# A change to a kernel

A Trainium2 kernel in raw Bass for eight cores. Each change is traced through the code before it is run; then its result is given, and at the end why.

## The inputs

The reference program's inputs, by name, type and shape, before any split over the cores:

~~~text
L0_attn_x: float32 [8, 2048, 1024]
L0_attn_in_proj_w: float32 [3088, 1024]
L0_attn_conv_w: float32 [3072, 1, 4]
L0_attn_conv_b: float32 [3072]
L0_attn_w_base: float32 [16]
L0_attn_out_proj_w: float32 [1024, 1024]
L0_ffn_w_gate: float32 [8, 1024]
L0_ffn_w_in: float32 [8, 4096, 1024]
L0_ffn_w_out: float32 [8, 1024, 4096]
L1_attn_Wqkv: float32 [1024, 3072]
L1_attn_bqkv: float32 [3072]
L1_attn_Wout: float32 [1024, 1024]
L1_attn_bout: float32 [1024]
L1_ffn_U1: float32 [1024, 256]
L1_ffn_V1: float32 [256, 4096]
L1_ffn_b1: float32 [4096]
L1_ffn_U2: float32 [4096, 256]
L1_ffn_V2: float32 [256, 1024]
L1_ffn_b2: float32 [1024]
~~~

## The kernel

This version passes the check below. Parts that the changes do not touch are left out, as marked.

~~~python
import math
import contextlib
import numpy as np
import ml_dtypes
import concourse.bass as bass
import concourse.mybir as mybir
from concourse.bass_utils import run_bass_kernel_spmd
F32 = mybir.dt.float32
BF16 = mybir.dt.bfloat16
AF = mybir.ActivationFunctionType
ALU = mybir.AluOpType
AX = mybir.AxisListType
BF = ml_dtypes.bfloat16
NCORES = 8
T = 2048
D = 1024
NT = T // 128
ND = D // 128
NPAIR = 8
KB = 1024
TW = 3968
def alibi_slopes(n_heads=16):
    def pow2(n):
        start = 2 ** (-(2 ** -(math.log2(n) - 3)))
        return [start ** i for i in range(n)]
    assert math.log2(n_heads).is_integer()
    return np.asarray(pow2(n_heads), dtype=np.float32)
# ... lines 28 to 39 left out
    sl = alibi_slopes(16).reshape(8, 1, 2, 1).astype(np.float64)
    c["toep"] = np.exp(-sl * dist[None, :, None, :]).astype(BF)
    return c
CONST_SPECS = {
# ... lines 44 to 52 left out
EARLY = ("ident", "identf", "tri", "hblk", "dsel", "hsel", "hselT")
WEIGHT_SPECS = {
# ... lines 55 to 74 left out
class Prog:
    ARENA_BYTES = 207 * KB
    def __init__(self, nc):
        self.nc = nc
        arena = nc.alloc_sbuf_tensor("arena", [128, self.ARENA_BYTES], mybir.dt.uint8)
        self.base = nc.lookup_mloc(arena).addr
    def sb_at(self, name, shape, dtype, off):
        size = int(np.prod(shape[1:])) * (2 if dtype == BF16 else 4)
        assert off % 4 == 0 and off + size <= self.ARENA_BYTES, (name, off, size)
        return self.nc.alloc_sbuf_tensor_at(name, shape, dtype, offset=self.base + off)
class Region:
    def __init__(self, P, off, size):
        self.P = P
        self.off = off
        self.end = off + size
    def __call__(self, name, shape, dtype):
        self.off = (self.off + 31) // 32 * 32
        h = self.P.sb_at(name, shape, dtype, self.off)
        self.off += int(np.prod(shape[1:])) * (2 if dtype == BF16 else 4)
        assert self.off <= self.end, (name, self.off, self.end)
        return h
def prep_units(q):
    units = []
    for u in range(12):
        units.append(("ip", q, u))
        if u >= 1:
            units.append(("cv", q, u - 1))
        if u - 1 == 2 and q > 0:
            units.append(("tO", q, 0))
        if u - 1 == 4 and q > 0:
            units.append(("tO", q, 1))
        if u - 1 == 6:
            units.append(("tI", q, 0))
        if u - 1 == 8:
            units.append(("tI", q, 1))
    units.append(("cv", q, 11))
    if q == 0:
        units.append(("tO", q, 0))
        units.append(("tO", q, 1))
    return units
UNIT_COST = {"ip": 8.0, "cv": 4.0, "tO": 2.5, "tI": 2.5, "tY": 2.5}
# ... lines 116 to 129 left out
FILL = fill_table()
def unit_counts():
    order = prep_units(0) + [u for hp in range(NPAIR) for st in FILL[hp] for u in st]
    order.append(("tY", NPAIR - 1, 1))
    ring, bank = {}, {}
    for u in order:
        if u[0] in ("ip", "cv"):
            ring[u] = len(ring)
        else:
            bank[u] = len(bank)
    return ring, bank
RING, TBANK = unit_counts()
def expert_order():
    seq = []
    for e in range(8):
        for v in range(64):
            if e >= 1 and v == 3:
                seq += [("a", e - 1, tt) for tt in range(NT)]
            seq.append(("p", e, v))
    return seq + [("a", 7, tt) for tt in range(NT)]
EXPERTS = expert_order()
def attention_steps():
    slopes = alibi_slopes(16)
    steps = []
    for p in range(NPAIR):
        for qc in range(4):
            for kt in range(16):
                gap = max(0, kt * 128 - (qc * 512 + 511), qc * 512 - (kt * 128 + 127))
                if slopes[2 * p + 1] * gap < 200.0:
                    steps.append((p, qc, kt))
    return steps
STEPS = attention_steps()
NSTEP = len(STEPS)
U_FIRST = {}
U_LAST = {}
# ... lines 165 to 167 left out
QKV_UNITS = (("q", 0), ("k", 0), ("k", 1), ("v", 0), ("v", 1), ("k", 2), ("t", 0), ("k", 3),
             ("v", 2), ("v", 3), ("q", 1), ("t", 1), ("q", 2), ("q", 3))
def qkv_index(p, kind, b):
    return p * len(QKV_UNITS) + QKV_UNITS.index((kind, b))
def qkv_fill():
    table = [[] for _ in range(NSTEP)]
    for p in range(NPAIR - 1):
        lo, hi = U_FIRST[4 * p], U_LAST[4 * p + 3] + 1
        pieces = [(p + 1, kind, b, k) for kind, b in QKV_UNITS for k in range(4)]
        ends = [U_FIRST[4 * p + qc] + 3 for qc in range(4)]
        shares = [i for i in range(lo, hi - 2) for _ in range(4 if i in ends else 1)]
        for n, piece in enumerate(pieces):
            table[shares[n * len(shares) // len(pieces)]].append(piece)
    return table
QKV_FILL = qkv_fill()
# ... lines 183 to 201 left out
FFN_AUX, AUXI = ffn_aux()
R_STEP = {min(U_LAST[u] + 9, U_LAST[u + 1] + 1): u for u in range(31)}
def build_program():
    nc = bass.Bass("TRN2", target_bir_lowering=False)
    x_h = nc.dram_tensor("x", [T, D], F32, kind="ExternalInput").ap()
    out_h = nc.dram_tensor("out", [T, D], F32, kind="ExternalOutput").ap()
    C = {}
    for name, (shape, dt) in CONST_SPECS.items():
        C[name] = nc.dram_tensor(name, shape, dt, kind="ExternalInput").ap()
    W = {}
    for name, shape in WEIGHT_SPECS.items():
        W[name] = nc.dram_tensor(name, shape, F32, kind="ExternalInput").ap()
    den_dram = nc.dram_tensor("den", [32, 2, 512], F32, kind="Internal").ap()
    inv_dram = nc.dram_tensor("inv", [32, 2, 512], F32, kind="Internal").ap()
    spill = nc.dram_tensor("spill", [128, NT, 1024], F32, kind="Internal").ap()
    x_tiles = x_h.rearrange("(a p) d -> p a d", p=128)
    with contextlib.ExitStack() as stack:
        P = Prog(nc)
        XR, LN, CO, DY = 0, 64 * KB, 96 * KB, 105 * KB
        CH, WACC, WEV = DY, DY + 64 * KB, DY + 96 * KB
        xres = P.sb_at("xres", [128, NT, 1024], F32, XR)
        lnT = P.sb_at("lnT", [128, ND, T], BF16, LN)
        co = Region(P, CO, 9 * KB)
        ident = co("ident", [128, 128], BF16)
        identf = co("identf", [128, 128], F32)
        tri = co("tri", [128, 128], BF16)
        hblk = co("hblk", [128, 128], BF16)
        bn6 = co("bn6", [128, NT, 2, 6], F32)
        mv = co("mv", [128, NT, 2], F32)
        ve = co("ve", [128, NT], F32)
        sd = co("sd", [128, NT], F32)
        rstd = co("rstd", [128, NT], F32)
        cw = co("cw", [128, 24, 4], F32)
        cb = co("cb", [128, 24], F32)
        wbase = co("wbase", [128, 1], F32)
        bqkv = co("bqkv", [128, 24], F32)
        b1 = co("b1", [128, 32], F32)
        wA = co("wA", [128, 8, 16], BF16)
        wgT = co("wgT", [128, 8, 8], BF16)
        rbd = co("rbd", [128, 2, 128], BF16)
        tab_off = co.off
        tabs = co("tabs", [128, 4, 16, 16], F32)
        gt = Region(P, (tab_off + 31) // 32 * 32, 4 * KB)
        mo_lg = gt("mo_lg", [128, 16, 8], F32)
        mo_g1 = gt("mo_g1", [128, 16, 8], F32)
# ... lines 247 to 265 left out
        YT = P.sb_at("YT", [128, 8, T], BF16, WACC)
        pro = Region(P, WACC, 32 * KB)
        xs = pro("xs", [128, 6, 1024], F32)
        ln_tm = pro("ln_tm", [128, 2, 1024], BF16)
        ln_tm1 = P.sb_at("ln_tm1", [128, 2, 1024], BF16, WEV + 2 * KB)
        dc = Region(P, CH, 32 * KB)
        dsel = dc("dsel", [128, 8], F32)
# ... lines 273 to 303 left out
        wacc = P.sb_at("wacc", [128, 8, 1024], F32, WACC)
        ln_tm2 = P.sb_at("ln_tm2", [128, 2, 1024], BF16, WACC)
        pR = nc.alloc_psum_tensor("pR", [128, 1024], F32)
        pG = nc.alloc_psum_tensor("pG", [128, 1024], F32)
        pY = nc.alloc_psum_tensor("pY", [128, 1024], F32)
        pT = nc.alloc_psum_tensor("pT", [128, 512], F32)
        pS = nc.alloc_psum_tensor("pS", [128, 512], F32)
        pTb = pT[:, :].bitcast(BF16)
        pSb = pS[:, :].bitcast(BF16)
        tbank = [pTb, pSb]
        acc = [pY, pR, pG]
        def sem(name):
            return stack.enter_context(nc.semaphore(name))
        c_ld, w_ld, wa_ld, opw_ld = sem("c_ld"), sem("w_ld"), sem("wa_ld"), sem("opw_ld")
        xs_ld = [sem("xs_ld%d" % i) for i in range(6)]
        ipw_ld = [sem("ipw_ld%d" % i) for i in range(4)]
        xr_ld = [sem("xr_ld%d" % i) for i in range(4)]
        ch_ld = [sem("ch_ld%d" % i) for i in range(3)]
        l_st = [sem("l_st%d" % i) for i in range(4)]
        l_sq = [sem("l_sq%d" % i) for i in range(4)]
        l_nm = [sem("l_nm%d" % i) for i in range(4)]
        l_tp = [sem("l_tp%d" % i) for i in range(4)]
        l_te = [sem("l_te%d" % i) for i in range(4)]
        wp_mm, dec_pe, dec_dve, dec_act = (sem("wp_mm"), sem("dec_pe"), sem("dec_dve"),
                                           sem("dec_act"))
        zero_set, dg_set = sem("zero_set"), sem("dg_set")
        r_mm, r_ev, t_mm, t_ev = sem("r_mm"), sem("r_ev"), sem("t_mm"), sem("t_ev")
        g_mm, g_mk, g_off = sem("g_mm"), sem("g_mk"), sem("g_off")
        s_mm, s_cp = sem("s_mm"), sem("s_cp")
        y_mm, y_rd, y_tm = sem("y_mm"), sem("y_rd"), sem("y_tm")
        o_mm, o_res = sem("o_mm"), sem("o_res")
        p_mm, p_act, p_dve = sem("p_mm"), sem("p_act"), sem("p_dve")
        lg_mm, g_dd, g_q = sem("lg_mm"), sem("g_dd"), sem("g_q")
        a_mm, a_ev = sem("a_mm"), sem("a_ev")
        N_RING, N_TB = len(RING), len(TBANK)
        CT = (16, 8, 0)
        DVE_W, DVE_E, DVE_CUM, DVE_E2, DVE_D, DVE_ND, DVE_AB, DVE_TED, DVE_TAB = range(1, 10)
        PE_W, PE_AL, PE_BC, PE_ND, PE_NB, PE_TED, PE_TAB = range(1, 8)
        ACT_X, ACT_EB = 1, 2
        def dve_stats(dve, n, i, src):
            dve.bn_stats(bn6[:, i, 0, :], src[:, 0:512])
            dve.bn_stats(bn6[:, i, 1, :], src[:, 512:1024])
            dve.drain()
            dve.bn_aggr(mv[:, i, :], bn6[:, i].rearrange("p a b -> p (a b)"))
            dve.drain()
            ins = dve.tensor_scalar_add(ve[:, i:i + 1], mv[:, i, 1:2], 1e-5)
            if i % 2 == 1:
                ins.then_inc(l_st[n], 1)
        def act_root(act, n, g):
            act.wait_ge(l_st[n], g + 1)
            act.activation(sd[:, 2 * g:2 * g + 2], ve[:, 2 * g:2 * g + 2],
                           AF.Sqrt).then_inc(l_sq[n], 1)
        def dve_normalise(dve, n, g, src, dst):
            dve.wait_ge(l_sq[n], g + 1)
            dve.reciprocal(rstd[:, 2 * g:2 * g + 2], sd[:, 2 * g:2 * g + 2])
            dve.drain()
            for i in (2 * g, 2 * g + 1):
                if i >= 2:
                    dve.wait_ge(l_tp[n], i - 1)
                dve.tensor_scalar(dst[:, i % 2, :], src(i), mv[:, i, 0:1], rstd[:, i:i + 1],
                                  ALU.subtract, ALU.mult).then_inc(l_nm[n], 1)
        def pe_transpose_ln(pe, n, i, src):
            pe.wait_ge(l_nm[n], i + 1)
            if i >= 2:
                pe.wait_ge(l_te[n], i - 1)
            for k in range(ND):
                ins = pe.transpose(tbank[i % 2][:, k * 128:(k + 1) * 128],
                                   src[:, i % 2, k * 128:(k + 1) * 128], ident[:])
            ins.then_inc(l_tp[n], 1)
        def act_evac_ln(act, n, i):
            act.wait_ge(l_tp[n], i + 1)
            act.activation(lnT[:, :, i * 128:(i + 1) * 128],
                           tbank[i % 2].rearrange("p (a b) -> p a b", a=ND),
                           AF.Identity).then_inc(l_te[n], 1)
        def pe_unit(pe, unit):
            kind, q, u = unit
            if kind in ("ip", "cv"):
                r = RING[unit]
                ps = pR[:, (r % 2) * 512:(r % 2) * 512 + 512]
                if r >= 2:
                    pe.wait_ge(r_ev, r - 1)
                j, b = divmod(u, 4)
                m = q * 3 + j
                if kind == "ip":
                    pe.wait_ge(ipw_ld[m % 4], 16 * (m // 4 + 1))
                    for dt in range(ND):
                        ins = pe.matmul(ps, ipw[:, m % 4, dt, :],
                                        lnT[:, dt, b * 512:(b + 1) * 512],
                                        start=(dt == 0), stop=(dt == ND - 1))
                else:
                    pe.wait_ge(dg_set, m + 1)
                    for k in range(4):
                        ins = pe.matmul(ps, dg[:, m % 2, k, :],
                                        xraw[:, m % 2, b * 512 + k:b * 512 + k + 512],
                                        start=(k == 0), stop=(k == 3))
                ins.then_inc(r_mm, 1)
                return
            n = TBANK[unit]
            if n >= 1:
                pe.wait_ge(t_ev, n)
            if kind == "tO":
                pe.wait_ge(r_ev, RING[("cv", q, 2 * u + 1)] + 1)
                src, lo = xcO[:, :], u * 1024
            elif kind == "tI":
                pe.wait_ge(r_ev, RING[("cv", q, 4 + 2 * u + 1)] + 1)
                src, lo = xcI[:, q % 2, :], u * 1024
            else:
                pe.wait_ge(y_tm, q * 4 + 2 * u + 2)
                src, lo = Ytm[:].rearrange("p a b -> p (a b)"), u * 1024
            for k in range(8):
                ins = pe.transpose(pTb[:, k * 128:(k + 1) * 128],
                                   src[:, lo + k * 128:lo + (k + 1) * 128], ident[:])
            ins.then_inc(t_mm, 1)
        def act_unit(act, unit):
            kind, q, u = unit
            if kind in ("ip", "cv"):
                r = RING[unit]
                ps = pR[:, (r % 2) * 512:(r % 2) * 512 + 512]
                j, b = divmod(u, 4)
                m = q * 3 + j
                act.wait_ge(r_mm, r + 1)
                if kind == "ip":
                    act.activation(xraw[:, m % 2, 3 + b * 512:3 + b * 512 + 512], ps,
                                   AF.Identity).then_inc(r_ev, 1)
                else:
                    dst = (xcO[:, :], xcI[:, q % 2, :], xcX[:, q % 2, :])[j]
                    act.activation(dst[:, b * 512:(b + 1) * 512], ps, AF.Identity,
                                   bias=cb[:, CT[j] + q:CT[j] + q + 1]).then_inc(r_ev, 1)
            elif kind == "tI":
                act.wait_ge(t_mm, TBANK[unit] + 1)
                act.activation(Itm[:, q % 2, u * 8:(u + 1) * 8, :],
                               pTb.rearrange("p (a b) -> p a b", a=8),
                               AF.Identity).then_inc(t_ev, 1)
            elif kind == "tY":
                act.wait_ge(t_mm, TBANK[unit] + 1)
                act.activation(YT[:, q, u * 1024:(u + 1) * 1024], pTb,
                               AF.Identity).then_inc(t_ev, 1)
        def dve_unit(dve, unit):
            kind, q, u = unit
            if kind == "ip" and u % 4 == 0:
                m = q * 3 + u // 4
                if m >= 2:
                    last = ("cv", (m - 2) // 3, ((m - 2) % 3) * 4 + 3)
                    dve.wait_ge(r_mm, RING[last] + 1)
                ct = CT[m % 3] + q
                dve.tensor_tensor(dg[:, m % 2],
                                  ident[:, None, :].broadcast_to([128, 4, 128]),
                                  cw[:, ct, :, None].broadcast_to([128, 4, 128]),
                                  ALU.mult).then_inc(dg_set, 1)
            elif kind == "tO":
                dve.wait_ge(t_mm, TBANK[unit] + 1)
                for k, dst in ((0, Oe), (1, Od)):
                    ins = dve.tensor_tensor(
                        dst[:, q % 2, u * 8:(u + 1) * 8, :]
                        .rearrange("p t (h c) -> p t h c", h=2),
                        pTb.rearrange("p (t h c) -> p t h c", t=8, h=2),
                        tabs[:, k, u * 8:(u + 1) * 8, 2 * q:2 * q + 2][:, :, :, None]
                        .broadcast_to([128, 8, 2, 64]), ALU.mult)
                ins.then_inc(t_ev, 1)
# ... lines 463 to 513 left out
        def dve_masks(dve, s):
            dve.wait_ge(g_mm, s + 1)
            for h in range(2):
                dve.tensor_tensor(mt[:, s % 2, h],
                                  pG[:, h * 512:(h + 1) * 512]
                                  .rearrange("p (a b) -> p a b", a=4),
                                  tri[:, None, :].broadcast_to([128, 4, 128]),
                                  ALU.mult).then_inc(g_mk, 1)
        def act_offdiag(act, s):
            for h in range(2):
                act.wait_ge(g_mk, 2 * s + 1 + h)
                act.activation(goff[0:64, s % 2, h, :, 64:128],
                               pG[0:64, h * 512:(h + 1) * 512]
                               .rearrange("p (a b) -> p a b", a=4)[:, :, 64:128],
                               AF.Identity).then_inc(g_off, 1)
        def dve_state(dve, hp, t):
            k = hp * 15 + t
            dve.wait_ge(s_mm, k + 1)
            dve.tensor_tensor(rbd[:, k % 2, :], pS[:, 0:128], hblk[:],
                              ALU.mult).then_inc(s_cp, 1)
        def dve_combine(dve, s):
            hp, g = divmod(s, 4)
# ... lines 536 to 547 left out
        def pe_layer0(pe):
# ... lines 549 to 560 left out
            for k, unit in enumerate(prep_units(0)):
# ... lines 562 to 589 left out
                if k == 16:
                    pe.wait_ge(dec_dve, DVE_D)
                    for a, src in ((0, b_e), (1, b_d)):
                        for g in range(2):
                            ins = pe.transpose(
                                pY[:, a * 256 + g * 128:a * 256 + (g + 1) * 128],
                                src[:, g * 128:(g + 1) * 128], identf[:])
                    ins.then_inc(dec_pe, 1)
                if k == 20:
                    pe.wait_ge(dec_dve, DVE_AB)
                    for a, src in ((2, b_a), (3, b_b)):
                        for g in range(2):
                            ins = pe.transpose(
                                pY[:, a * 256 + g * 128:a * 256 + (g + 1) * 128],
                                src[:, g * 128:(g + 1) * 128], identf[:])
                    ins.then_inc(dec_pe, 1)
                pe_unit(pe, unit)
            pe_scores(pe, 0)
            for hp in range(NPAIR):
                for t in range(16):
                    for unit in FILL[hp][t]:
                        pe_unit(pe, unit)
                    s = hp * 4 + t // 4
                    if t % 4 == 3 and s < 31:
# ... lines 614 to 619 left out
            for tt in range(NT):
                if tt >= 2:
                    pe.wait_ge(o_res, tt - 1)
                ps = (pR, pG)[tt % 2]
                for nh in range(2):
                    for a in range(8):
                        ins = pe.matmul(ps[:, nh * 512:(nh + 1) * 512],
                                        YT[:, a, tt * 128:(tt + 1) * 128],
                                        opw[:, a, nh * 512:(nh + 1) * 512],
                                        start=(a == 0), stop=(a == 7))
                ins.then_inc(o_mm, 1)
                if tt >= 5:
                    pe_transpose_ln(pe, 1, tt - 5, ln_tm1)
        def act_layer0(act):
            for g in range(9):
                if g < 8:
                    act_root(act, 0, g)
                if g >= 1:
                    act_evac_ln(act, 0, 2 * g - 2)
                    act_evac_ln(act, 0, 2 * g - 1)
            for k, unit in enumerate(prep_units(0)):
                if k == 5:
                    act.wait_ge(dec_dve, DVE_E)
                    for m in range(4):
                        sl = slice(m * 64, (m + 1) * 64)
                        act.activation(b_d[:, sl], b2[:, sl], AF.Exp, scale=-1.0,
                                       bias=b3[:, m * 64 + 63:m * 64 + 64],
                                       accum_out=ndp[:, m:m + 1])
                        act.activation(sdo[:, sl], b2[:, sl], AF.Exp,
                                       bias=nmx[:, m:m + 1])
                    act.activation(b_e[:, :], b2[:, :], AF.Exp, scale=-1.0)
                    act.activation(b3e[:, :], b3[:, :], AF.Exp)
                    act.drain().then_inc(dec_act, 1)
                    act.wait_ge(dec_dve, DVE_CUM)
                    act.activation(eb[:, 0:32], cum[:, 1:33], AF.Exp, scale=-1.0)
                    act.activation(eb[:, 32:64], cmn[:, 0:32], AF.Exp)
                    act.drain().then_inc(dec_act, 1)
                act_unit(act, unit)
            act.wait_ge(zero_set, 1)
            act_offdiag(act, 0)
            for hp in range(NPAIR):
                for t in range(16):
                    for unit in FILL[hp][t]:
                        act_unit(act, unit)
                    s = hp * 4 + t // 4
                    if t % 4 == 3 and s < 31:
                        act_offdiag(act, s + 1)
            act_unit(act, ("tY", NPAIR - 1, 1))
            act_root(act, 1, 0)
            act_root(act, 1, 1)
            for tt in range(5, NT):
                if tt % 2 == 1:
                    act_root(act, 1, tt // 2)
                act_evac_ln(act, 1, tt - 5)
        def dve_layer0(dve):
            dve.memset(xraw[:, :, 0:3], 0.0)
            dve.memset(goff[:], 0.0)
            dve.drain().then_inc(zero_set, 1)
            for g in range(9):
                if g < 8:
                    for i in (2 * g, 2 * g + 1):
                        dve.wait_ge(xs_ld[i % 6], 16 * (i // 6 + 1))
                        dve_stats(dve, 0, i, xs[:, i % 6, :])
                if g >= 1:
                    dve_normalise(dve, 0, g - 1, lambda i: xs[:, i % 6, :], ln_tm)
            dve.wait_ge(w_ld, 80)
            dve.wait_ge(c_ld, 16 * len(EARLY))
            dve_unit(dve, ("ip", 0, 0))
            dve_unit(dve, ("ip", 0, 4))
            dve.wait_ge(wp_mm, 1)
            dve.tensor_copy(wsb[:], pY[:, 0:256]).then_inc(dec_dve, 1)
            dve.wait_ge(dec_pe, PE_W)
            dve.tensor_scalar_mul(bw[:], pG[:, 0:256], wbase[:, 0:1])
            dve.drain()
            for m in range(4):
                sl = slice(m * 64, (m + 1) * 64)
                dve.tensor_tensor_scan(b2[:, sl], bw[:, sl], bw[:, sl], 0.0,
                                       ALU.add, ALU.bypass)
            dve.drain()
            for m in range(4):
                sl = slice(m * 64, (m + 1) * 64)
                dve.tensor_tensor_scan(b3[:, sl], b2[:, sl], b2[:, sl], 1e30,
                                       ALU.min, ALU.bypass)
            dve.tensor_copy(al[:], b2[:].rearrange("p (m l) -> p m l", m=4)[:, :, 63])
            dve.reduce_max(nmx[:], b2[:].rearrange("p (m l) -> p m l", m=4), AX.X,
                           negate=True)
            dve.drain()
            dve.tensor_tensor(ew[:], al[:].rearrange("p (g c) -> p g c", g=2)[:, :, None, :]
                              .broadcast_to([128, 2, 8, 2]),
                              dsel[:, None, :, None].broadcast_to([128, 2, 8, 2]), ALU.mult)
            dve.drain().then_inc(dec_dve, 1)
            dve.memset(scr[:, 0:1], 0.0)
# ... lines 712 to 715 left out
            dve.drain()
            dve.tensor_tensor_scan(cmn[:], cum[:], cum[:], 1e30, ALU.min, ALU.bypass)
            dve.drain().then_inc(dec_dve, 1)
            dve.wait_ge(dec_pe, PE_BC)
            dve.tensor_tensor(em[:], pG[:, 288:352].rearrange("p (k t c) -> p k t c", k=4, t=8),
                              dsel[:, None, :, None].broadcast_to([128, 4, 8, 2]), ALU.mult)
            dve.drain()
            dve.reduce_sum(er[:].rearrange("p (k c) -> p k c", k=4),
                           em[:].rearrange("p k t c -> p k c t"), AX.X)
            dve.drain()
            dve.wait_ge(dec_act, ACT_X)
            dve.tensor_tensor(qn[:], ndp[:], er[:, 0:4], ALU.mult)
            dve.drain()
            dve.tensor_tensor(ew[:], qn[:].rearrange("p (g c) -> p g c", g=2)[:, :, None, :]
# ... lines 730 to 761 left out
            dve.drain()
            dve.reciprocal(inv[:], inv[:])
            dve.tensor_tensor(sdo[:].rearrange("p (m l) -> p m l", m=4),
                              sdo[:].rearrange("p (m l) -> p m l", m=4),
                              er[:, 4:8][:, :, None].broadcast_to([128, 4, 64]), ALU.mult)
            dve.drain()
            dve.tensor_tensor(b_a[:], b3e[:], inv[:], ALU.mult)
            dve.tensor_tensor(b_b[:], sdo[:], inv[:], ALU.mult)
            dve.drain().then_inc(dec_dve, 1)
            dve.wait_ge(dec_pe, PE_TED)
# ... lines 772 to 776 left out
            dve.drain().then_inc(dec_dve, 1)
            for unit in prep_units(0):
                if unit[0] == "tO":
                    dve_unit(dve, unit)
            dve_masks(dve, 0)
            for hp in range(NPAIR):
                for t in range(16):
                    for unit in FILL[hp][t]:
                        dve_unit(dve, unit)
                    s = hp * 4 + t // 4
                    if t % 4 == 3 and s < 31:
                        dve_masks(dve, s + 1)
                    if t <= 14:
                        dve_state(dve, hp, t)
                    if t % 4 == 3:
                        dve_combine(dve, s)
            for tt in range(NT):
                dve.wait_ge(o_mm, tt + 1)
                if tt % 4 == 0:
                    dve.wait_ge(xr_ld[tt // 4], 16)
                dve.tensor_tensor(xres[:, tt, :], (pR, pG)[tt % 2][:, :], xres[:, tt, :],
                                  ALU.add).then_inc(o_res, 1)
                dve.drain()
                dve_stats(dve, 1, tt, xres[:, tt, :])
                if tt % 2 == 1 and tt >= 3:
                    dve_normalise(dve, 1, tt // 2 - 1, lambda i: xres[:, i, :], ln_tm1)
            dve_normalise(dve, 1, 7, lambda i: xres[:, i, :], ln_tm1)
        def evacuated(n):
            kind, e, v = EXPERTS[n]
            if kind == "a":
                return a_ev, e * NT + v + 1
            if v < 8:
                return p_act, e * 8 + v + 1
            return p_dve, e * 56 + v - 7
        def pe_experts(pe):
            pe.wait_ge(o_res, NT)
            for n, (kind, e, v) in enumerate(EXPERTS):
                if kind == "a":
                    if v == 0:
# ... lines 816 to 824 left out
                    if e == 7 and v >= 5:
                        pe_transpose_ln(pe, 2, v - 5, ln_tm2)
                    continue
                c, dt = e * 8 + v // 8, v % 8
                if dt == 0:
                    pe.wait_ge(ch_ld[c % 3], 32 * (c // 3 + 1))
                if e == 0 and v in (2, 4, 6, 8, 10):
                    pe_transpose_ln(pe, 1, NT - 6 + v // 2, ln_tm1)
                if e == 0 and v == 14:
                    pe_logits(pe)
# ... lines 835 to 843 left out
            for i in range(NT - 5, NT):
                pe_transpose_ln(pe, 2, i, ln_tm2)
        def pe_logits(pe):
            pe.wait_ge(l_te[1], NT)
            for tt in range(NT):
                for a in range(ND):
                    ins = pe.matmul(pS[:, tt * 8:(tt + 1) * 8],
                                    lnT[:, a, tt * 128:(tt + 1) * 128], wgT[:, a, :],
                                    start=(a == 0), stop=(a == ND - 1))
            ins.then_inc(lg_mm, 1)
        def act_experts(act):
            for n, (kind, e, v) in enumerate(EXPERTS):
                if kind == "p" and v < 8:
                    act.wait_ge(p_mm, e * 64 + v + 1)
                    if e >= 1:
                        act.wait_ge(p_dve, (e - 1) * 56 + 48 + v + 1)
                    act.activation(wacc[:, v, :], acc[n % 3][:, :],
                                   AF.Identity).then_inc(p_act, 1)
                if kind == "p" and e == 0 and v in (2, 4, 6, 8, 10):
                    act_evac_ln(act, 1, NT - 6 + v // 2)
                if kind == "p" and e == 0 and v == 32:
                    act.wait_ge(g_dd, 1)
                    act.activation(mo_gs[:, 3, :], mo_gs[:, 2, :], AF.Exp).then_inc(g_q, 1)
        def dve_gates(dve, step):
            m1n, m2n, dd, qq, invd, glo = (mo_gs[:, i, :] for i in range(6))
            lg = mo_lg
            if step == 0:
                dve.wait_ge(lg_mm, 1)
                dve.tensor_copy(lg[:], pS[:, 0:128].rearrange("p (a b) -> p a b", a=16))
            elif step == 1:
                dve.reduce_max(m1n, lg[:], AX.X, negate=True)
            elif step == 2:
                dve.tensor_tensor(mo_g1[:], lg[:], m1n[:, :, None].broadcast_to([128, 16, 8]),
                                  ALU.add)
            elif step == 3:
                dve.tensor_single_scalar(mo_g1[:], mo_g1[:], 0.0, ALU.is_ge)
            elif step == 4:
                dve.scalar_tensor_tensor(mo_g2[:], mo_g1[:], -1e30, lg[:], ALU.mult, ALU.add)
            elif step == 5:
                dve.reduce_max(m2n, mo_g2[:], AX.X, negate=True)
            elif step == 6:
                dve.tensor_tensor(mo_g2[:], mo_g2[:],
                                  m2n[:, :, None].broadcast_to([128, 16, 8]), ALU.add)
                dve.tensor_tensor(dd, m1n, m2n, ALU.subtract)
                dve.drain().then_inc(g_dd, 1)
            elif step == 7:
                dve.tensor_single_scalar(mo_g2[:], mo_g2[:], 0.0, ALU.is_ge)
            elif step == 18:
                dve.wait_ge(g_q, 1)
                dve.tensor_scalar_add(invd, qq, 1.0)
            elif step == 19:
                dve.reciprocal(invd, invd)
            elif step == 20:
                dve.tensor_tensor(glo, qq, invd, ALU.mult)
                dve.tensor_tensor(mo_gates[:], mo_g1[:],
                                  invd[:, :, None].broadcast_to([128, 16, 8]), ALU.mult)
            elif step == 21:
                dve.tensor_tensor(mo_g2[:], mo_g2[:], glo[:, :, None].broadcast_to([128, 16, 8]),
                                  ALU.mult)
            elif step == 22:
                dve.tensor_tensor(mo_gates[:], mo_gates[:], mo_g2[:], ALU.add)
            else:
                return
            dve.drain()
        def dve_experts(dve):
            for n, (kind, e, v) in enumerate(EXPERTS):
                if kind == "a":
                    dve.wait_ge(a_mm, e * NT + v + 1)
                    if e >= 1:
                        dve.wait_ge(a_ev, (e - 1) * NT + v + 1)
                    dve.scalar_tensor_tensor(xres[:, v, :], acc[n % 3][:, :],
                                             mo_gates[:, v, e:e + 1], xres[:, v, :],
                                             ALU.mult, ALU.add).then_inc(a_ev, 1)
                    if e == 7:
                        dve.drain()
                        dve_stats(dve, 2, v, xres[:, v, :])
                        if v % 2 == 1 and v >= 3:
                            dve_normalise(dve, 2, v // 2 - 1, lambda i: xres[:, i, :], ln_tm2)
                    continue
                if v < 8:
                    continue
                k, dt = divmod(v, 8)
                dve.wait_ge(p_mm, e * 64 + v + 1)
                if k == 1:
                    dve.wait_ge(p_act, e * 8 + dt + 1)
                else:
                    dve.wait_ge(p_dve, e * 56 + (k - 2) * 8 + dt + 1)
                if k < 7:
                    dst = wacc[:, dt, :]
                else:
                    dst = weT[:, dt, :]
                    if e >= 1 and dt == 0:
                        dve.wait_ge(a_mm, e * NT)
                dve.tensor_tensor(dst, acc[n % 3][:, :], wacc[:, dt, :],
                                  ALU.add).then_inc(p_dve, 1)
                if e == 0 and v >= 16:
                    dve_gates(dve, v - 16)
            dve_normalise(dve, 2, 7, lambda i: xres[:, i, :], ln_tm2)
        def act_apply(act):
            act_root(act, 2, 0)
            act_root(act, 2, 1)
            for tt in range(5, NT):
                if tt % 2 == 1:
                    act_root(act, 2, tt // 2)
                act_evac_ln(act, 2, tt - 5)
            for i in range(NT - 5, NT):
                act_evac_ln(act, 2, i)
        def sp_layers(sp):
            for name, dst in zip(EARLY, (ident, identf, tri, hblk, dsel, hsel, hselT)):
                sp.dma_start(out=dst[:], in_=C[name]).then_inc(c_ld, 16)
            for i in range(NT):
                if i >= 6:
                    sp.wait_ge(l_nm[0], i - 5)
                sp.dma_start(out=xs[:, i % 6, :], in_=x_tiles[:, i, :]).then_inc(xs_ld[i % 6], 16)
            sp.wait_ge(t_mm, N_TB)
            sp.wait_ge(y_tm, 32)
            for k in range(4):
                sp.dma_start(out=xres[:, 4 * k:4 * k + 4, :],
                             in_=x_tiles[:, 4 * k:4 * k + 4, :]).then_inc(xr_ld[k], 16)
        def pool_layers(pool):
# ... lines 964 to 988 left out
        def act_small_loads(act):
            act.dma_start(out=cw[:], in_=W["cw"]).then_inc(w_ld, 16)
            act.dma_start(out=cb[:], in_=W["cb"]).then_inc(w_ld, 16)
            act.dma_start(out=wbase[:], in_=W["wbase"]).then_inc(w_ld, 16)
            act.dma_start(out=bqkv[:], in_=W["bqkv"]).then_inc(w_ld, 16)
            act.dma_start(out=b1[:], in_=W["b1"]).then_inc(w_ld, 16)
        OT = P.sb_at("OT", [128, 8, T], BF16, DY)
# ... lines 996 to 1006 left out
        ln_tm3 = lq("ln_tm3", [128, 2, 1024], BF16)
# ... lines 1008 to 1026 left out
        NU = len(QKV_UNITS)
# ... lines 1028 to 1105 left out
        def act_attention(act):
            for i in range(NSTEP):
                act.wait_ge(sc_mm, i + 1)
                if i >= 4:
                    act.wait_ge(pv_mm, i - 3)
                act.activation(eS[:, i % 4, :], pS2[i % 2][:, :], AF.Exp).then_inc(sc_ex, 1)
        def dve_inverse(dve, u):
            dve.wait_ge(dn_ld, 16 * (u + 1))
            dve.reciprocal(rct[:, u % 2, :], dent[:, u % 2, :]).then_inc(rc_set, 1)
        def dve_attention(dve):
            dve.memset(vt[:, :, :, 64:128], 0.0)
# ... lines 1117 to 1121 left out
            for i in range(NSTEP + 3):
                if i < NSTEP:
# ... lines 1124 to 1129 left out
                    dve.tensor_tensor(es, es, toep[:, p % 2, :, off:off + 512],
                                      ALU.mult).then_inc(sc_al, 1)
                    for pp, kind, b, k in QKV_FILL[i]:
                        if k == 3:
# ... lines 1134 to 1145 left out
        def sp_attention(sp):
# ... lines 1147 to 1151 left out
            for p in range(2):
                sp.wait_ge(sp_st[p], 64)
                sp.wait_ge(l_nm[2], 12 + 4 * p)
                sp.dma_start(out=toep[:, p], in_=C["toep"][p]).then_inc(t_ld[p], 16)
            for u in range(32):
# ... lines 1157 to 1184 left out
        def pool_attention(pool):
            pool.wait_ge(p_dve, 8 * 56)
            for p in range(2):
                pool.dma_start(out=wq[:, p], in_=W["Wqkv"][p]).then_inc(wq_ld[p], 16)
            pool.wait_ge(l_nm[2], NT)
            pool.wait_ge(bo_ld, 16)
            for tt in range(8):
# ... lines 1192 to 1194 left out
            for u in range(32):
# ... lines 1196 to 1203 left out
                pool.wait_ge(ib_ld[u % 2], 32 * (u // 2 + 1))
                sl = slice((u % 4) * 512, (u % 4 + 1) * 512)
                pool.tensor_tensor(OT[0:64, p, sl], stA[0:64, u % 2, :],
                                   invb[0:64, u % 2, :], ALU.mult)
                pool.tensor_tensor(OT[64:128, p, sl], stB[64:128, u % 2, :],
                                   invb[64:128, u % 2, :], ALU.mult).then_inc(u_nm, 1)
            pool.wait_ge(u_nm, 32)
            pool.dma_start(out=U1[:], in_=W["U1"]).then_inc(f_ld, 16)
# ... lines 1212 to 1214 left out
            for tt in range(8, NT):
                pool.wait_ge(sp_ld[(tt - 8) // 4], 16)
                pool.tensor_tensor(xres[:, tt, :], xres[:, tt, :], bo_b[:],
                                   ALU.add).then_inc(bo_add, 1)
        def pe_wo(pe):
            pe.wait_ge(wo_ld, 16)
            pe.wait_ge(u_ev, 32)
            for tt in range(NT):
# ... lines 1223 to 1232 left out
                ins.then_inc(w_mm, 1)
                if tt >= 5:
                    pe_transpose_ln(pe, 3, tt - 5, ln_tm3)
        def dve_wo(dve):
            for tt in range(NT):
                dve.wait_ge(w_mm, tt + 1)
                dve.wait_ge(bo_add, tt + 1)
                dve.tensor_tensor(xres[:, tt, :], acc[tt % 3][:, :], xres[:, tt, :],
                                  ALU.add).then_inc(w_res, 1)
                dve.drain()
                dve_stats(dve, 3, tt, xres[:, tt, :])
                if tt % 2 == 1 and tt >= 3:
                    dve_normalise(dve, 3, tt // 2 - 1, lambda i: xres[:, i, :], ln_tm3)
            dve_normalise(dve, 3, 7, lambda i: xres[:, i, :], ln_tm3)
        def act_wo(act):
            act_root(act, 3, 0)
            act_root(act, 3, 1)
            for tt in range(5, NT):
                if tt % 2 == 1:
                    act_root(act, 3, tt // 2)
                act_evac_ln(act, 3, tt - 5)
        V1 = P.sb_at("V1", [128, 2, 4096], BF16, DY + 32 * KB)
        U2 = P.sb_at("U2", [128, 32, 256], BF16, DY + 48 * KB)
        V2 = P.sb_at("V2", [128, 2, 1024], BF16, DY + 64 * KB)
        U1 = P.sb_at("U1", [128, 8, 256], BF16, DY + 92 * KB)
        b2_b = P.sb_at("b2_b", [128, 1024], F32, DY + 84 * KB)
        PT = P.sb_at("PT", [128, 2, T], BF16, DY)
        QT = P.sb_at("QT", [128, 2, T], BF16, DY + 8 * KB)
        Hs = P.sb_at("Hs", [128, 4, 512], BF16, DY + 16 * KB)
        qacc = [pR, pG]
        def pe_ffn_aux(pe, kind, a, b, k):
            if kind == "tr":
                pe_transpose_ln(pe, 3, a, ln_tm3)
                return
            n = AUXI[(kind, a, b)]
# ... lines 1268 to 1286 left out
        def dve_ffn_aux(dve, kind, a, b):
            n = AUXI[(kind, a, b)]
            dve.wait_ge(x_mm, n + 1)
            if kind == "u1":
                dve.tensor_copy(PT[:, b, a * 512:(a + 1) * 512],
                                pring[n % 2][:, :]).then_inc(x_ev, 1)
            else:
                dve.wait_ge(b2_add, a + 1)
                sl = slice(b * 512, (b + 1) * 512)
                dve.tensor_tensor(xres[:, a, sl], pring[n % 2][:, :], xres[:, a, sl],
                                  ALU.add).then_inc(x_ev, 1)
        def pe_ffn(pe):
# ... lines 1299 to 1308 left out
            for j in range(130):
                if j < 128:
# ... lines 1311 to 1320 left out
                    ins.then_inc(v1_mm, 1)
                    for unit in FFN_AUX[j]:
                        pe_ffn_aux(pe, *unit)
                if j >= 2:
                    tc, fs = divmod(j - 2, 32)
# ... lines 1326 to 1336 left out
        def act_ffn(act):
            act.wait_ge(u1_mm, 1)
            act.activation(PT[:, :, 0:512], pG[:, :].rearrange("p (a b) -> p a b", a=2),
                           AF.Identity).then_inc(u1_ev, 1)
            for j in range(128):
                fs = j % 32
                act.wait_ge(v1_mm, j + 1)
                if j >= 4:
                    act.wait_ge(u2_mm, j - 3)
                act.activation(Hs[:, j % 4, :], pY[:, (j % 2) * 512:(j % 2) * 512 + 512],
                               AF.Gelu_apprx_tanh, bias=b1[:, fs:fs + 1]).then_inc(v1_ge, 1)
                for unit in FFN_AUX[j]:
                    if unit[0] == "tr":
                        act_evac_ln(act, 3, unit[1])
        def dve_ffn(dve):
            for j in range(130):
                if j < 128:
                    for kind, a, b, k in FFN_AUX[j]:
                        if kind != "tr" and k == 3:
                            dve_ffn_aux(dve, kind, a, b)
                if j >= 2 and (j - 2) % 32 == 31:
                    tc = (j - 2) // 32
                    dve.wait_ge(u2_mm, j - 1)
                    dve.tensor_copy(QT[:, :, tc * 512:(tc + 1) * 512],
                                    qacc[tc % 2][:, :].rearrange("p (a b) -> p a b", a=2)
                                    ).then_inc(u2_ev, 1)
            for n in range(8):
                dve_ffn_aux(dve, "v2", 12 + n // 2, n % 2)
        def pool_ffn(pool):
            pool.wait_ge(b2_ld, 16)
            for tt in range(NT):
                pool.wait_ge(l_nm[3], tt + 1)
                pool.tensor_tensor(xres[:, tt, :], xres[:, tt, :], b2_b[:],
                                   ALU.add).then_inc(b2_add, 1)
        def sp_ffn(sp):
            for tt in range(NT):
                sp.wait_ge(x_ev, AUXI[("v2", tt, 1)] + 1)
                sp.dma_start(out=out_h[tt * 128:(tt + 1) * 128, :],
                             in_=xres[:, tt, :]).then_inc(o_st, 16)
            sp.wait_ge(o_st, 16 * NT)
        with nc.Block() as blk:
            @blk.sync
            def sync_program(sp):
                sp_layers(sp)
                sp_attention(sp)
                sp_ffn(sp)
            @blk.tensor
            def tensor_program(pe):
                pe_layer0(pe)
                pe_experts(pe)
                pe_attention(pe)
                pe_wo(pe)
                pe_ffn(pe)
            @blk.vector
            def vector_program(dve):
                dve_layer0(dve)
                dve_experts(dve)
                dve_attention(dve)
                dve_wo(dve)
                dve_ffn(dve)
            @blk.scalar
            def scalar_program(act):
                act_small_loads(act)
                act_layer0(act)
                act_experts(act)
                act_apply(act)
                act_attention(act)
                act_wo(act)
                act_ffn(act)
            @blk.gpsimd
            def gpsimd_program(pool):
                pool_layers(pool)
                pool_attention(pool)
                pool_ffn(pool)
    return nc
_PROG_CACHE = {}
def rows128(a):
    n = a.shape[0] // 128
    return np.ascontiguousarray(a.reshape((n, 128) + a.shape[1:]).swapaxes(0, 1))
def kernel(**inputs):
# ... lines 1417 to 1422 left out
    wmap = {
# ... lines 1424 to 1427 left out
        "wbase": np.tile(inp["L0_attn_w_base"], 8)[:, None],
# ... lines 1429 to 1455 left out
~~~

## The check

Each version is built for the chip and then run in the instruction-level simulator with its race detector on. The run must end, and the outputs must be finite and agree with the reference within bounds. A version can fail by a data race, a semaphore race, a deadlock, NaN or inf, wrong values, a read of memory that it has not written, or a refusal by the build. The simulator fills memory that was never written with NaN and refuses most reads of bytes that still belong to an earlier tile. The race detector takes semaphore waits and drains, with what follows from them, as order. Queue order serves between TensorE's matmuls and transposes, except in the row-tile case below; on another engine it does not order a compute instruction's write after an earlier compute instruction's read, whatever the distance. It also counts as data races, when nothing orders them, two engines on one PSUM bank and 32-partition quadrant, reads included; two matmuls from different row tiles of one tiling mode into one bank and quadrant; and two Pool instructions in which different Q7 cores both read or both write the same 16 partitions, the cores being counted from each operand's start partition. A wait on an engine's compute instruction covers its earlier compute instructions. Most reads of SBUF or PSUM bytes last written under another tensor's name are refused, padding included.

## Change 1, to the kernel above

~~~diff
--- before.py
+++ after.py
@@ -231,6 +231,7 @@
         ve = co("ve", [128, NT], F32)
         sd = co("sd", [128, NT], F32)
         rstd = co("rstd", [128, NT], F32)
+        nbias = co("nbias", [128, NT], F32)
         cw = co("cw", [128, 24, 4], F32)
         cb = co("cb", [128, 24], F32)
         wbase = co("wbase", [128, 1], F32)
@@ -321,6 +322,7 @@
         ch_ld = [sem("ch_ld%d" % i) for i in range(3)]
         l_st = [sem("l_st%d" % i) for i in range(4)]
         l_sq = [sem("l_sq%d" % i) for i in range(4)]
+        l_rs = [sem("l_rs%d" % i) for i in range(4)]
         l_nm = [sem("l_nm%d" % i) for i in range(4)]
         l_tp = [sem("l_tp%d" % i) for i in range(4)]
         l_te = [sem("l_te%d" % i) for i in range(4)]
@@ -353,15 +355,19 @@
             act.wait_ge(l_st[n], g + 1)
             act.activation(sd[:, 2 * g:2 * g + 2], ve[:, 2 * g:2 * g + 2],
                            AF.Sqrt).then_inc(l_sq[n], 1)
-        def dve_normalise(dve, n, g, src, dst):
+        def dve_scale(dve, n, g):
+            sl = slice(2 * g, 2 * g + 2)
             dve.wait_ge(l_sq[n], g + 1)
-            dve.reciprocal(rstd[:, 2 * g:2 * g + 2], sd[:, 2 * g:2 * g + 2])
-            dve.drain()
-            for i in (2 * g, 2 * g + 1):
-                if i >= 2:
-                    dve.wait_ge(l_tp[n], i - 1)
-                dve.tensor_scalar(dst[:, i % 2, :], src(i), mv[:, i, 0:1], rstd[:, i:i + 1],
-                                  ALU.subtract, ALU.mult).then_inc(l_nm[n], 1)
+            dve.reciprocal(rstd[:, sl], sd[:, sl])
+            dve.drain()
+            dve.scalar_tensor_tensor(nbias[:, sl], mv[:, sl, 0], -1.0, rstd[:, sl],
+                                     ALU.mult, ALU.mult).then_inc(l_rs[n], 1)
+        def act_normalise(act, n, i, src, dst):
+            act.wait_ge(l_rs[n], i // 2 + 1)
+            if i >= 2:
+                act.wait_ge(l_tp[n], i - 1)
+            act.activation(dst[:, i % 2, :], src, AF.Identity, bias=nbias[:, i:i + 1],
+                           scale=rstd[:, i:i + 1]).then_inc(l_nm[n], 1)
         def pe_transpose_ln(pe, n, i, src):
             pe.wait_ge(l_nm[n], i + 1)
             if i >= 2:
@@ -375,6 +381,19 @@
             act.activation(lnT[:, :, i * 128:(i + 1) * 128],
                            tbank[i % 2].rearrange("p (a b) -> p a b", a=ND),
                            AF.Identity).then_inc(l_te[n], 1)
+        def act_ln_tiles(act, n, dst):
+            for tt in range(NT):
+                if tt % 2 == 1:
+                    act_root(act, n, tt // 2)
+                    if tt >= 3:
+                        for i in range(tt - 3, min(tt - 1, NT - 3)):
+                            act_normalise(act, n, i, xres[:, i, :], dst)
+                if tt >= 5:
+                    act_evac_ln(act, n, tt - 5)
+        def act_ln_tail(act, n, i, dst):
+            act_evac_ln(act, n, i)
+            if i + 2 < NT:
+                act_normalise(act, n, i + 2, xres[:, i + 2, :], dst)
         def pe_unit(pe, unit):
             kind, q, u = unit
             if kind in ("ip", "cv"):
@@ -631,12 +650,15 @@
                 if tt >= 5:
                     pe_transpose_ln(pe, 1, tt - 5, ln_tm1)
         def act_layer0(act):
-            for g in range(9):
+            for g in range(10):
                 if g < 8:
                     act_root(act, 0, g)
-                if g >= 1:
-                    act_evac_ln(act, 0, 2 * g - 2)
-                    act_evac_ln(act, 0, 2 * g - 1)
+                if 1 <= g < 9:
+                    for i in (2 * g - 2, 2 * g - 1):
+                        act_normalise(act, 0, i, xs[:, i % 6, :], ln_tm)
+                if g >= 2:
+                    act_evac_ln(act, 0, 2 * g - 4)
+                    act_evac_ln(act, 0, 2 * g - 3)
             for k, unit in enumerate(prep_units(0)):
                 if k == 5:
                     act.wait_ge(dec_dve, DVE_E)
@@ -665,12 +687,7 @@
                     if t % 4 == 3 and s < 31:
                         act_offdiag(act, s + 1)
             act_unit(act, ("tY", NPAIR - 1, 1))
-            act_root(act, 1, 0)
-            act_root(act, 1, 1)
-            for tt in range(5, NT):
-                if tt % 2 == 1:
-                    act_root(act, 1, tt // 2)
-                act_evac_ln(act, 1, tt - 5)
+            act_ln_tiles(act, 1, ln_tm1)
         def dve_layer0(dve):
             dve.memset(xraw[:, :, 0:3], 0.0)
             dve.memset(goff[:], 0.0)
@@ -681,7 +698,7 @@
                         dve.wait_ge(xs_ld[i % 6], 16 * (i // 6 + 1))
                         dve_stats(dve, 0, i, xs[:, i % 6, :])
                 if g >= 1:
-                    dve_normalise(dve, 0, g - 1, lambda i: xs[:, i % 6, :], ln_tm)
+                    dve_scale(dve, 0, g - 1)
             dve.wait_ge(w_ld, 80)
             dve.wait_ge(c_ld, 16 * len(EARLY))
             dve_unit(dve, ("ip", 0, 0))
@@ -799,8 +816,8 @@
                 dve.drain()
                 dve_stats(dve, 1, tt, xres[:, tt, :])
                 if tt % 2 == 1 and tt >= 3:
-                    dve_normalise(dve, 1, tt // 2 - 1, lambda i: xres[:, i, :], ln_tm1)
-            dve_normalise(dve, 1, 7, lambda i: xres[:, i, :], ln_tm1)
+                    dve_scale(dve, 1, tt // 2 - 1)
+            dve_scale(dve, 1, 7)
         def evacuated(n):
             kind, e, v = EXPERTS[n]
             if kind == "a":
@@ -860,7 +877,7 @@
                     act.activation(wacc[:, v, :], acc[n % 3][:, :],
                                    AF.Identity).then_inc(p_act, 1)
                 if kind == "p" and e == 0 and v in (2, 4, 6, 8, 10):
-                    act_evac_ln(act, 1, NT - 6 + v // 2)
+                    act_ln_tail(act, 1, NT - 6 + v // 2, ln_tm1)
                 if kind == "p" and e == 0 and v == 32:
                     act.wait_ge(g_dd, 1)
                     act.activation(mo_gs[:, 3, :], mo_gs[:, 2, :], AF.Exp).then_inc(g_q, 1)
@@ -918,7 +935,7 @@
                         dve.drain()
                         dve_stats(dve, 2, v, xres[:, v, :])
                         if v % 2 == 1 and v >= 3:
-                            dve_normalise(dve, 2, v // 2 - 1, lambda i: xres[:, i, :], ln_tm2)
+                            dve_scale(dve, 2, v // 2 - 1)
                     continue
                 if v < 8:
                     continue
@@ -938,16 +955,11 @@
                                   ALU.add).then_inc(p_dve, 1)
                 if e == 0 and v >= 16:
                     dve_gates(dve, v - 16)
-            dve_normalise(dve, 2, 7, lambda i: xres[:, i, :], ln_tm2)
+            dve_scale(dve, 2, 7)
         def act_apply(act):
-            act_root(act, 2, 0)
-            act_root(act, 2, 1)
-            for tt in range(5, NT):
-                if tt % 2 == 1:
-                    act_root(act, 2, tt // 2)
-                act_evac_ln(act, 2, tt - 5)
+            act_ln_tiles(act, 2, ln_tm2)
             for i in range(NT - 5, NT):
-                act_evac_ln(act, 2, i)
+                act_ln_tail(act, 2, i, ln_tm2)
         def sp_layers(sp):
             for name, dst in zip(EARLY, (ident, identf, tri, hblk, dsel, hsel, hselT)):
                 sp.dma_start(out=dst[:], in_=C[name]).then_inc(c_ld, 16)
@@ -1242,15 +1254,10 @@
                 dve.drain()
                 dve_stats(dve, 3, tt, xres[:, tt, :])
                 if tt % 2 == 1 and tt >= 3:
-                    dve_normalise(dve, 3, tt // 2 - 1, lambda i: xres[:, i, :], ln_tm3)
-            dve_normalise(dve, 3, 7, lambda i: xres[:, i, :], ln_tm3)
+                    dve_scale(dve, 3, tt // 2 - 1)
+            dve_scale(dve, 3, 7)
         def act_wo(act):
-            act_root(act, 3, 0)
-            act_root(act, 3, 1)
-            for tt in range(5, NT):
-                if tt % 2 == 1:
-                    act_root(act, 3, tt // 2)
-                act_evac_ln(act, 3, tt - 5)
+            act_ln_tiles(act, 3, ln_tm3)
         V1 = P.sb_at("V1", [128, 2, 4096], BF16, DY + 32 * KB)
         U2 = P.sb_at("U2", [128, 32, 256], BF16, DY + 48 * KB)
         V2 = P.sb_at("V2", [128, 2, 1024], BF16, DY + 64 * KB)
@@ -1347,7 +1354,7 @@
                                AF.Gelu_apprx_tanh, bias=b1[:, fs:fs + 1]).then_inc(v1_ge, 1)
                 for unit in FFN_AUX[j]:
                     if unit[0] == "tr":
-                        act_evac_ln(act, 3, unit[1])
+                        act_ln_tail(act, 3, unit[1], ln_tm3)
         def dve_ffn(dve):
             for j in range(130):
                 if j < 128:
~~~

### Trace

1. Hunks in order.
 - New `nbias` [128,16] F32 in `co`.
 - New semaphores `l_rs[0..3]`.
 - `dve_normalise` becomes `dve_scale` (writes `rstd`, `nbias`; increments `l_rs`) plus `act_normalise` (waits `l_rs`, `l_tp`; writes `ln_tm*`; increments `l_nm`).
 - `act_ln_tiles` and `act_ln_tail` are new.
 - `act_layer0` runs ten trips with normalise before evacuation; its layer-1 part calls `act_ln_tiles`.
 - DVE calls `dve_scale` in layers 0 to 3.
 - `act_experts`, `act_apply`, `act_wo` and `act_ffn` use the helpers.

2. Space in `co`, in bytes. ident to hblk 1280; bn6 768 gives 2048; mv 128, ve, sd, rstd and nbias 64 each give 2432; cw 384, cb 96 give 2912; wbase 4, aligned, 2944; bqkv 96, b1 128 give 3168; wA 256, wgT 128, rbd 512 give 4064; tabs 4096 ends at 8160. The limit is 9216. `gt` starts at 4064 and has 4 KB, also ending at 8160. Lines 247 to 265 are left out; the printed sum leaves 1056 bytes.

3. Operands. `scalar_tensor_tensor(nbias[:, sl], mv[:, sl, 0], -1.0, rstd[:, sl], mult, mult)` has shapes [128,2] throughout, all SBUF from partition 0, giving -mean*rstd. The Trainium skill's ScalarE page states that ACTIVATE computes func(scale*in+bias), with either taken as a [128,1] pointer. So `AF.Identity` with `scale=rstd`, `bias=nbias` gives (x-mean)*rstd in fp32, stored as bf16. Values agree.

4. Same-engine reads on DVE. `rstd` is written, then `dve.drain()`, then read. `mv` is written in `dve_stats`, followed by a drain. Across layers, `bn_aggr` overwrites `mv` after the drain following `bn_stats`, so the earlier read by the new instruction is finished.

5. Are `rstd` and `nbias` safe across ACT? ACT waits `l_rs[n] >= i//2+1`; the increment sits on the `nbias` write and covers the earlier reciprocal. Rewriting in layer n+1 needs `l_sq[n+1]`, which ACT increments after all its layer-n normalises in program order. A wait on an engine's compute instruction covers its earlier compute instructions, so the rewrite is ordered.

6. Layer 0, `xs`. SP reloads slot i%6 after `l_nm[0] >= i-5`, now ACT's count after reading tile i-6. The DVE statistics reads precede `l_rs`, which ACT waited on. ACT's own view of the load follows through DVE's `xs_ld` wait.

7. Layer 0, can the loop block? At g=1: root 1, normalise 0, 1. At g=2: root 2, normalise 2 (`l_tp>=1`), 3 (`l_tp>=2`), then evacuate 0, 1. PE transposes tiles 0 and 1 without an `l_te` wait.
 At g=5, normalise 9 needs `l_tp>=8`, tile 7's transpose, which needs `l_te>=6`; ACT had evacuated tiles 0 to 5 by g=4. At g=8, normalise 15 needs tile 13, which needs `l_te>=12`; tiles 0 to 11 were done at g=7. At g=9, tiles 14 and 15 are evacuated.
 DVE at g=5 loads tile 11 after `l_nm>=6`, tile 5 at ACT's g=3, which needs `l_rs>=3`, from `dve_scale(0,2)` at DVE's g=3. No cycle. The PE lines 549 to 560 are left out.

8. `ln_tm` slots: tile i overwrites i-2 after `l_tp >= i-1`, so the PE read of tile i-2 is done.

9. Layer 1, `act_ln_tiles`. tt=3: root 1, normalise 0, 1. tt=5: root 2, normalise 2 (`l_tp>=1`, PE's tt=5) and 3 (`l_tp>=2`, PE's tt=6), evacuate 0. PE's tt=6 matmul needs `o_res>=5`, DVE's tt=4; DVE needs only `l_sq>=1` by then.
 At tt=9, normalise 7 needs tile 5 at PE's tt=10; that needs `l_te>=4` (tile 3, evacuated at tt=8) and `o_res>=9`, DVE's tt=8, where `l_sq>=3` suffices.
 At tt=15, range(12,13) normalises tile 12 only, needing tile 10 at PE's tt=15, and tile 10 is evacuated. Progress holds.

10. Layer 1 tail in `act_experts`. v=2: evacuate 11, normalise 13 with `l_tp>=12`. v=4: evacuate 12, normalise 14. v=6: evacuate 13, normalise 15. v=8 and 10: evacuate 14, 15. PE transposes tile 13 at v=6 needing `l_nm>=14`, given at ACT's v=2; tile 15 at v=10 needs 16, given at v=6. The `wacc` evacuations PE needs through the `acc` ring come earlier on ACT. All 16 of `l_te[1]` arrive before `pe_logits` at v=14.

11. New reads of `xres` by ACT: who overwrites? In experts, DVE waits `a_mm`; PE's first apply comes after all sixteen `l_nm[1]` waits, so ACT's reads precede. In layer 2, `toep` waits `l_nm[2] >= 12+4*p`, tiles 0 to 11 or 0 to 15, now counted by the reader itself. Pool waits `l_nm[2] >= NT`. In layer 3 Pool waits `l_nm[3] >= tt+1`, and DVE's `v2` add waits `b2_add`. All closed.

12. `ln_tm2` lies over `wacc`. Does ACT write it while DVE still reads `wacc`? `act_normalise(2, 0)` waits `l_rs[2]>=1`, incremented at e=7, v=3 of the apply, after all `wacc` reads on DVE. Ordered. `ln_tm1` and `ln_tm3` are likewise written only after DVE reaches the point where it used to write them.

13. Layer 2 trips repeat step 9, with PE's ring wait on tile tt-2. The tail in `act_apply`: evacuate 11, normalise 13, and so on; PE's final loop takes tiles 11 to 15, with 11 and 12 already normalised, 13 enabled by the first tail. It ends at `l_nm[2]=16`.

14. Layer 3: tiles 0 to 12 in `act_wo`, the rest on `tr` units. The placement in `ffn_aux` is partly left out. Even with 11, 12 and 13 in one j, PE increments `l_tp` for 11, ACT evacuates it and normalises 13, and PE goes on. ACT at j needs `v1_mm>=j+1`, incremented before PE's aux units, and `u2_mm>=j-3`, from iteration j-2.

15. Removed DVE waits on `l_tp`: does a later DVE write lean on them? `memset(vt...)` follows `dve_scale(2,7)`. Earlier, DVE never waited for tiles 14 and 15 of `ln_tm2`, which fill both slots, so `vt` could not lie there. Nor could it lie in `xres`: tiles 0 to 7 are live, and that memset has no wait for the spill. In layer 0, `dve_scale(0,7)` waits `l_sq>=8`, covering ACT's reads through tile 11; tiles 12 to 15 sat directly before the `dg` write even on DVE. Addresses in lines 273 to 303 and 1008 to 1026 are left out; nothing printed conflicts.

16. PSUM. Normalising touches none. The transposes into `pT`/`pS` follow `l_nm`, which carries DVE's order through `l_rs` and ACT's earlier evacuations.

17. Weighing: no fault was found. The riskiest access is ACT's late read of `xres` tiles 12 to 15 in layer 2 against the `toep` load; `sp.wait_ge(l_nm[2], 12 + 4 * p)` closes it. The remaining doubt lies in left-out addresses. The forecast is a pass.

Verdict before the run: it passes the check (chance of passing: 87 in 100).

### Result

The version passed the check.

## Why change 1 passed

A near version deadlocked:

~~~text
DeadlockException: Deadlock detected!
simulate(): machine quiescent with 5 timeline(s) still parked — deadlock:
  Core 0: PE waits for ACT, ACT waits for PE.
  Core 0: PE is stuck at I-15974 (EventSemaphore, just before kernel.py:1324): u1_ev (Sem205) is 0 and must be >= 1. ACT I-24023 (Activation, kernel.py:1346) would add 1, but comes 5 instructions after I-24018, where ACT is stuck.
  Core 0: ACT is stuck at I-24018 (EventSemaphore, just before kernel.py:369): l_tp3 (Sem140) is 11 and must be >= 12. PE I-15991 (Matmult, kernel.py:376) would add 1, but comes 17 instructions after I-15974, where PE is stuck; 4 more instructions would add to it.
[cut]
~~~

From that version to this one:

~~~diff
--- before.py
+++ after.py
@@ -387,5 +387,5 @@
                     act_root(act, n, tt // 2)
                     if tt >= 3:
-                        for i in (tt - 3, tt - 2):
+                        for i in range(tt - 3, min(tt - 1, NT - 3)):
                             act_normalise(act, n, i, xres[:, i, :], dst)
                 if tt >= 5:
@@ -393,5 +393,5 @@
         def act_ln_tail(act, n, i, dst):
             act_evac_ln(act, n, i)
-            if i in (NT - 4, NT - 3):
+            if i + 2 < NT:
                 act_normalise(act, n, i + 2, xres[:, i + 2, :], dst)
         def pe_unit(pe, unit):
~~~

The tightest place is the handover from `act_wo` to `act_ffn` in layer 3. `act_normalise` for tile i waits for `l_tp` to reach i-1. `pe_wo` transposes only tiles up to `tt - 5`, which at tt=15 is tile 10, so it leaves `l_tp3` at 11. Tile 11 is transposed by a `tr` unit in the FFN, which PE reaches only after its wait for `u1_ev`; ACT supplies that count in `act_ffn`, after `act_wo` has finished.

The near version ran `for i in (tt - 3, tt - 2)`, so at tt=15 it normalised tiles 12 and 13. Tile 13 needs 12. The message shows just that: ACT is stuck with `l_tp3` at 11 and must see 12, PE is stuck with `u1_ev` at 0, and I-24023 lies 5 instructions behind I-24018.

Here `range(tt - 3, min(tt - 1, NT - 3))` gives `range(12, 13)`: tile 12 alone, needing 11, which `pe_wo` supplies. Tile 13 moves to `act_ln_tail`, where `i + 2 < NT` normalises it after tile 11 is evacuated. The rule comes from code and message: a wait placed before an engine's own increment must not need work that the other engine does only after that increment.

The trace in hindsight. The forecast was right. The deciding count is in step 9, "range(12,13) normalises tile 12 only", carried to layer 3 by step 14's "tiles 0 to 12 in `act_wo`". The trace never names the `u1_ev` wait between `pe_wo` and the first `tr` unit, so its closure there is incomplete.

Step 15 is false in "tiles 12 to 15 sat directly before the `dg` write": in the old code the `dve.drain()` inside the normalise of tiles 14 and 15 came after tiles 12 and 13. Step 13's "PE's ring wait on tile tt-2" is not supported: the printed ring `acc[n % 3]` has three slots, so reuse calls for tile tt-3, and the wait itself is left out. In step 7 it is SP that loads tile 11; DVE only waits for it.

Step 17 calls the `toep` load the riskiest. For p=0 its wait is 12, covering tiles 0 to 11; only p=1 waits for 16.

Steps 14, 15 and 17 rest partly on left-out lines (`ffn_aux`, `pe_ffn`, addresses). The result settles those doubts for the simulator; the chip was not run.

To carry over. When work is moved onto an engine that must later release its partner, take the last trips of the loop and check that every count waited for is produced by the partner before it waits for anything that engine does only later. Here the bound was tile 12, because `pe_wo` stops at tile 10.
